# A change to a kernel

A Trainium2 kernel in raw Bass. Each change is traced through the code before it is run; then its result is given, and at the end why.

## The inputs

From the reference program:

~~~python
kernel_name = 'mk_xattn_seq_d2_seqx_r2_f949a3'
~~~

The reference program's inputs, by name, type and shape:

~~~text
x: float32 [8, 100, 640]
ctx_2048: float32 [8, 722, 1024]
fside_S_0: float32 [100]
L0_xattn_Wq: float32 [640, 640]
L0_xattn_Wk: float32 [640, 1024]
L0_xattn_Wv: float32 [640, 1024]
L0_xattn_Wk_ip: float32 [640, 1024]
L0_xattn_Wv_ip: float32 [640, 1024]
L0_xattn_Wo: float32 [640, 640]
L0_xattn_bo: float32 [640]
L1_xattn_Wq: float32 [640, 640]
L1_xattn_Wk: float32 [1024, 640]
L1_xattn_Wv: float32 [1024, 640]
L1_xattn_Wk_ip: float32 [1024, 640]
L1_xattn_Wv_ip: float32 [1024, 640]
L1_xattn_Wout: float32 [640, 640]
L1_xattn_bout: float32 [640]
~~~

## The kernel

This version passes the check below. Parts that the changes do not touch are left out, as marked.

~~~python
from contextlib import ExitStack
import concourse.bass as bass
import numpy as np
from concourse import mybir
ALU = mybir.AluOpType
ACT = mybir.ActivationFunctionType
AX = mybir.AxisListType
F32 = mybir.dt.float32
F32R = mybir.dt.float32r
F16 = mybir.dt.float16
BF16 = mybir.dt.bfloat16
I32 = mybir.dt.int32
RMAX = bass.bass_isa.ReduceOp.max
P = 128
B, S, C, CC = 8, 100, 640, 1024
TOK = 722
H, D = 20, 32
TEXT = 77
IP = TOK - TEXT
LAYERS = 2
HG = P // D
G = H // HG
KT = CC // P
CT = C // P
KEY = 108
NIP = -(-IP // KEY)
NT = 1 + NIP
TP = TEXT + 1
IPP = KEY * NIP
HALF = IPP // 2
LAST = IP - KEY * (NIP - 1)
TOKP = TP + IPP
Q4 = HG * S
VS = 3 * D + 2
PW = Q4 + 32
MT = B * S // 2
STEPS = B * G
EARLY = 2
SC = float(D) ** -0.5
SEM = 0.5
TINY = 1e-30
TOP = 2.0 ** 14
EXP_BITS = 0x7F800000
LOWEST = -3.0e38
def xattn_pair_kernel(nc, ctx_d, x_d, w_d, wq_d, wo_d, bias_d, mask_d, const_d, x1_d, out_d):
    with ExitStack() as stack:
        def sb(name, shape, dt):
            return stack.enter_context(nc.sbuf_tensor(name, shape, dt))
        def psum(name, shape, dt=F32):
            return stack.enter_context(nc.psum_tensor(name, shape, dt))
        def sem(name):
            return stack.enter_context(nc.semaphore(name))
        w_hi = sb("w_hi", [P, 4, KT, C], F16)
        w_lo = sb("w_lo", [P, 4, KT, C], F16)
        c_hi = sb("c_hi", [P, KT, TOKP], F16)
        c_lo = sb("c_lo", [P, KT, TOKP], F16)
        raw = sb("raw", [P, KT * TOKP], F32)
        ctx_raw = raw[:, :].rearrange("p (k t) -> p k t", k=KT)
        xh = raw[:, 0:CT * MT].rearrange("p (c t) -> p c t", c=CT)
        wq = raw[:, CT * MT:CT * MT + CT * C].rearrange("p (k n) -> p k n", k=CT)
        qo = sb("qo", [P, CT, B * S], F32)
        work = sb("work", [P, 2744 + TOKP + 512 + 3 * Q4], F32)
        w_raw = work[:, 0:KT * C]
        vst = work[:, 0:2744].bitcast(BF16).rearrange("p (b t h v) -> p b t h v", b=2, t=NT, h=HG)
        vT = work[:, 2744:2744 + TOKP]
        v_rest = work[:, 2744 + TOKP:2744 + TOKP + 512]
        prob = work[:, 2744 + TOKP + 512:2744 + TOKP + 512 + 3 * Q4].rearrange("p (r q) -> p r q", r=3)
        pwork = sb("pwork", [P, CT * C], F32)
        wo = pwork[:, :].rearrange("p (k n) -> p k n", k=CT)
        sel_raw = pwork[:, 0:2 * KEY]
        p_hi = pwork[:, 0:NT * PW // 2].bitcast(F16).rearrange("p (t q) -> p t q", t=NT)
        p_lo = pwork[:, NT * PW // 2:NT * PW].bitcast(F16).rearrange("p (t q) -> p t q", t=NT)
        k_hi = sb("k_hi", [P, 2, IPP], F32R)
        k_lo = sb("k_lo", [P, 2, IPP], F32R)
        kt32 = sb("kt32", [P, G, TP], F32)
        kt_hi = sb("kt_hi", [P, G, TP], F32R)
        kt_lo = sb("kt_lo", [P, G, TP], F32R)
        q_row = sb("q_row", [P, CT, S], F32)
        qbd = sb("qbd", [P, HG, S], F32)
        q_hi = sb("q_hi", [P, HG, S], F32R)
        q_lo = sb("q_lo", [P, HG, S], F32R)
# ... lines 82 to 88 left out
        bias = sb("bias", [P, LAYERS, CT], F32)
        mask = sb("mask", [S, LAYERS], F32)
        mx = sb("mx", [S, P], F32)
        semq = sb("semq", [S, 2, HALF], F32)
        semk = sb("semk", [KEY, NIP, S], F32)
        ti = sb("ti", [P, 2, HALF], F32)
        pT = sb("pT", [TEXT, S], F32)
        acc = sb("acc", [S, 2, HG, D], F32)
        den = sb("den", [S, 2, HG], F32)
        wscale = sb("wscale", [P, 4], F32)
        winv = sb("winv", [P, 4], F32)
        cs = sb("cs", [P, 8], F32)
        cparts = sb("cparts", [P, KT], F32)
        ws = sb("ws", [P, 4], F32)
# ... lines 103 to 107 left out
        rows = psum("rows", [P, 2, 512])
        st = psum("st", [P, 2, 512])
        pv = psum("pv", [P, 2, 512])
        banks = (bankA, bankB)
        const_in, sel_ok = sem("const_in"), sem("sel_ok")
        w_in, w_chain, w_high, w_low = sem("w_in"), sem("w_chain"), sem("w_high"), sem("w_low")
        ctx_parts = sem("ctx_parts")
        ctx_in, ctx_chain, ctx_high, ctx_low = sem("ctx_in"), sem("ctx_chain"), sem("ctx_high"), sem("ctx_low")
        wq_in, wo_in, xh_in = sem("wq_in"), sem("wo_in"), sem("xh_in")
        x1_out, y_out = sem("x1_out"), sem("y_out")
        lin_full, q_evac, out_evac = sem("lin_full"), sem("q_evac"), sem("out_evac")
        row_full, row_free = sem("row_full"), sem("row_free")
# ... lines 120 to 123 left out
        qrow_ok, qbd_ok, q_high, q_low = sem("qrow_ok"), sem("qbd_ok"), sem("q_high"), sem("q_low")
        s_full, sadd, p_high, p_low = sem("s_full"), sem("sadd"), sem("p_high"), sem("p_low")
        pv_full, pv_read, norm, o_sum = sem("pv_full"), sem("pv_read"), sem("norm"), sem("o_sum")
        probs, pads, inv_ok = sem("probs"), sem("pads"), sem("inv_ok")
        PRIMED = (s_full, pv_full, p_high, p_low, row_free, vt_full, v_res, v_parts, q_low, pv_read, qrow_ok)
        def after(eng, s, n):
            eng.wait_ge(s, n + 1 if s in PRIMED else n)
        def row_uses(l, last):
            names = [(n, 0) for n in ("logit", "ti", "pT", "semq", "semk")] if l else []
            for g in range(G):
                names += [(n, g) for n in ("max0", "max1", "max2", "max3", "shift")]
                if g:
                    names.append(("oT", g - 1))
                if g == G - 3 and not (l and last):
                    names.append(("cmax", g))
            return names + ([] if last else [("kt", 0)]) + [("oT", G - 1)]
        USES = [1 + (B - 1) * len(row_uses(l, False)) + len(row_uses(l, True)) for l in range(LAYERS)]
        def is_last(i):
            return isinstance(i, int) and i == B - 1
        def row_use(l, i, name, g=0):
            if name == "kt" and isinstance(i, int):
                return sum(USES[:l])
            return i * len(row_uses(l, False)) + (sum(USES[:l]) + 1 + row_uses(l, is_last(i)).index((name, g)))
        def step(l, i, g):
            return i * G + (l * STEPS + g)
        block = stack.enter_context(nc.Block())
        @block.sync
        def _(sp):
            sp.dma_start(const[:], const_d[:, 0:P + 3 * HG]).then_inc(const_in, 16)
            sp.dma_start(sel_raw, const_d[:, P + 3 * HG:]).then_inc(const_in, 16)
            sp.dma_start(bias[:], bias_d).then_inc(const_in, 16)
            sp.dma_start(mask[:], mask_d).then_inc(const_in, 16)
            sp.dma_start(raw[:], ctx_d[0]).then_inc(ctx_in, 16)
            def linear_half(l, half, first):
                sp.dma_start(xh, (x1_d if l == LAYERS else x_d)[half]).then_inc(xh_in, 16)
            for l in range(LAYERS):
                sp.wait_ge(ctx_low, KT * (l * B + 1))
                sp.dma_start(wq, wq_d[l]).then_inc(wq_in, 16)
                for half in range(2):
                    if half:
                        sp.wait_ge(q_evac, CT * (2 * l + 1))
                        if l:
                            sp.wait_ge(x1_out, 16)
                    sp.dma_start(xh, x_d[half]).then_inc(xh_in, 16)
                    if l == 1:
                        if half == 0:
                            after(sp, pv_full, STEPS)
                            sp.dma_start(wo, wo_d[0]).then_inc(wo_in, 16)
                        sp.wait_ge(out_evac, CT * (half + 1))
                        sp.dma_start(x1_d[half], xh).then_inc(x1_out, 16)
                sp.wait_ge(q_evac, CT * 2 * (l + 1))
                if l:
                    sp.wait_ge(x1_out, 32)
                with sp.Fori(0, B - l) as i:
                    sp.wait_ge(ctx_low, i * KT + KT * (l * B + 1))
                    sp.dma_start(raw[:], ctx_d[bass.ds(i + 1, 1)].rearrange("o p n -> (o p) n")).then_inc(ctx_in, 16)
            sp.wait_ge(ctx_low, KT * LAYERS * B)
            sp.dma_start(xh, x1_d[0]).then_inc(xh_in, 16)
            after(sp, pv_full, LAYERS * STEPS)
            sp.dma_start(wo, wo_d[1]).then_inc(wo_in, 16)
            for half in range(2):
                if half:
                    sp.wait_ge(y_out, 16)
                    sp.dma_start(xh, x1_d[1]).then_inc(xh_in, 16)
                sp.wait_ge(out_evac, CT * (half + 3))
                sp.dma_start(out_d[half], xh).then_inc(y_out, 16)
            sp.wait_ge(y_out, 32)
        @block.tensor
        def _(pe):
            lin = [0]
            def linear(weight, src, half, evac_of):
                for c in range(CT):
                    n = lin[0]
                    if c >= 2:
                        pe.wait_ge(evac_of, CT * half + c - 1)
                    for k in range(CT):
                        mm = nc.tensor.matmul(banks[n % 2][:, 0:MT], weight[:, k, c * P:(c + 1) * P], src(k),
                                              start=(k == 0), stop=(k == CT - 1))
                    mm.then_inc(lin_full, 1)
                    lin[0] += 1
            def out_phase(l):
                for half in range(2):
                    pe.wait_ge(wo_in, 16 * (l + 1))
                    pe.wait_ge(q_evac, CT * (2 * (l + 1) + (half if l == 0 else 0)))
                    if half and l == 1:
                        pe.wait_ge(out_evac, CT * 3)
                    linear(wo, lambda k: qo[:, k, half * MT:(half + 1) * MT], 2 * l + half, out_evac)
                    if l == 0:
                        q_half(1, half)
            def q_half(l, half):
                pe.wait_ge(wq_in, 16 * (l + 1))
                if l:
                    pe.wait_ge(out_evac, CT * (half + 1))
                else:
                    pe.wait_ge(xh_in, 16 * (half + 1))
                    if half:
                        pe.wait_ge(q_evac, CT)
                linear(wq, lambda k: xh[:, k, :], 2 * l + half, q_evac)
            def pairs(out, hi_lo_w, hi_lo_x, ks=range(KT), each_k=None):
                for k in ks:
                    if each_k:
# ... lines 225 to 229 left out
            def weights(w, g):
                return [lambda k, t=t: t[:, w, k, g * P:(g + 1) * P] for t in (w_hi, w_lo)]
            def tokens(a, b):
                return [lambda k, t=t: t[:, k, a:b] for t in (c_hi, c_lo)]
            def k_text(l, i):
                after(pe, row_free, row_use(l, i, "kt"))
                for g in range(G):
                    mm = pairs(rows[:, 0, g * TP:(g + 1) * TP], weights(0, g), tokens(0, TP))
                mm.then_inc(row_full, 1)
# ... lines 239 to 328 left out
            def o_turn(l, i, g):
                pe.wait_ge(o_sum, step(l, i, g) + 1)
                after(pe, row_free, row_use(l, i, "oT", g))
                nc.tensor.transpose(rows[:, 0, 0:S], acc[:, 0].rearrange("s h d -> s (h d)"),
                                    ident[0:S, 0:S]).then_inc(row_full, 1)
            def project(l, i, g):
                return {
                    "K0": lambda: k_unit(l, i, g, 0), "K1": lambda: k_unit(l, i, g, 1),
                    "K1a": lambda: k_unit(l, i, g, 1, range(0, KT // 2)),
                    "K1b": lambda: k_unit(l, i, g, 1, range(KT // 2, KT)),
                    "V0a": lambda: v_unit(l, i, g, 0, 0), "V0b": lambda: v_unit(l, i, g, 0, 1),
                    "V1a": lambda: v_unit(l, i, g, 1, 0), "V1b": lambda: v_unit(l, i, g, 1, 1),
                    "T0": lambda: v_turn(l, i, g, 0), "T1": lambda: v_turn(l, i, g, 1),
                    "PVa": lambda: weigh(l, i, g - 2, 0), "PVb": lambda: weigh(l, i, g - 2, 1),
                }
# ... lines 344 to 360 left out
                after(pe, row_free, row_use(l, i, "semq"))
# ... lines 362 to 365 left out
                after(pe, row_free, row_use(l, i, "semk"))
# ... lines 367 to 371 left out
            FIRST = {0: ("K0", "K1", "V0a", "V0b", "V1a", "V1b", "T0", "T1"),
                     1: ("V0b", "V1a", "V1b", "", "", "", "T0", "T1")}
            MIDDLE = ("K0", "PVa PVb", "K1", "V0a", "V0b", "V1a V1b", "T0", "T1")
            LAST_STEP = ("", "", "PVa", "", "PVb", "", "", "")
            def row(l, i):
                for g in range(G):
                    unit = project(l, i, g + 1)
                    places = [names.split() for names in
                              (FIRST[l] if g == 0 else LAST_STEP if g == G - 1 else MIDDLE)]
                    def fill(place):
                        for name in places[place]:
                            unit[name]()
                    if g == G - 1 and not is_last(i):
                        places[6], places[7] = ["K0"], ["K1"]
                    if l and g == 0:
                        semantic(l, i, unit)
                    for h in range(HG):
                        fill(h)
                        max_scores(l, i, g, h)
                    fill(4)
                    max_turn(l, i, g)
                    score_tile(l, i, g, 0), score_tile(l, i, g, 1)
                    add_shift(l, i, g, 0), add_shift(l, i, g, 1)
                    if 0 < g < G - 1:
                        o_turn(l, i, g - 1)
                    for j in range(2, NT):
                        if j == 4 and g == G - 3 and not (l and is_last(i)):
                            context_turn(l, i)
                        if j % 2 == 0:
                            fill(5 + (j - 2) // 2)
                        score_tile(l, i, g, j)
                        add_shift(l, i, g, j)
                o_turn(l, i, G - 2)
                if is_last(i):
                    weigh(l, i, G - 1, 0), weigh(l, i, G - 1, 1)
                    o_turn(l, i, G - 1)
                else:
                    k_text(l, i)
                    weigh(l, i, G - 1, 0), weigh(l, i, G - 1, 1)
                    for name in ("V0a", "V0b", "V1a", "T0", "V1b"):
                        unit[name]()
                    o_turn(l, i, G - 1)
                    unit["T1"]()
            pe.wait_ge(const_in, 64)
            for half in range(2):
                q_half(0, half)
            for l in range(LAYERS):
                pe.wait_ge(w_low, 8 * (l + 1))
                pe.wait_ge(q_evac, 2 * CT * (l + 1))
                pe.wait_ge(sel_ok, 2)
                pe.wait_ge(pads, l + 1)
                first = project(l, -1, G)
                first["K0"](), first["K1"]()
                k_text(l, -1)
                for name in ("V0a", "V0b", "V1a", "T0", "V1b", "T1"):
                    first[name]()
                with pe.Fori(0, B - 1) as i:
                    row(l, i)
                row(l, B - 1)
                after(pe, row_free, row_use(l, B - 1, "oT", G - 1) + 1)
                out_phase(l)
        @block.scalar
        def _(act):
            def load_weight(l, w):
                if w or l:
                    act.wait_ge(w_low, 2 * (4 * l + w))
                if l and w == 0:
                    after(act, pv_full, l * STEPS)
                act.dma_start(w_raw, w_d[l * 4 + w]).then_inc(w_in, 16)
            def split_weight(l, w):
                act.wait_ge(w_chain, 6 * (4 * l + w) + 6)
                for n in range(2):
                    a, b = n * KT // 2, (n + 1) * KT // 2
                    nc.scalar.activation(w_hi[:, w, a:b, :].rearrange("p k c -> p (k c)"), w_raw[:, a * C:b * C],
                                         ACT.Copy, scale=wscale[:, w:w + 1]).then_inc(w_high, 1)
            def split_context(k):
                nc.scalar.activation(c_hi[:, k, :], ctx_raw[:, k, :], ACT.Copy, scale=cs[:, 4:5]).then_inc(ctx_high, 1)
            def q_half(l, half):
                for c in range(CT):
                    n = (CT * half + c) if l == 0 else 2 * CT + 2 * CT * half + CT + c
                    act.wait_ge(lin_full, n + 1)
                    nc.scalar.activation(qo[:, c, half * MT:(half + 1) * MT], banks[n % 2][:, 0:MT],
                                         ACT.Copy).then_inc(q_evac, 1)
            def k_text(l, i):
                act.wait_ge(row_full, row_use(l, i, "kt") + 1)
                after(act, s_full, i * G * NT + (l * STEPS + G) * NT)
                nc.scalar.activation(kt32[:].rearrange("p g t -> p (g t)"), rows[:, 0, 0:G * TP], ACT.Copy,
                                     scale=inv[:, 0:1]).then_inc(row_free, 1)
                after(act, row_free, row_use(l, i, "kt") + 1)
                nc.scalar.activation(kt_hi[:], kt32[:], ACT.Copy).then_inc(kt_high, 1)
            def k_unit(l, i, g, c):
                u = step(l, i, g)
                act.wait_ge(k_full, 2 * u + (c + 1))
                if g == G and c == 0:
                    act.wait_ge(inv_ok, i + (l * B + 2))
# ... lines 467 to 506 left out
            def o_turn(l, i, g):
                act.wait_ge(row_full, row_use(l, i, "oT", g) + 1)
                nc.scalar.activation(qo[:, g, bass.ds(i * S, S)], rows[:, 0, 0:S], ACT.Copy).then_inc(row_free, 1)
            def project(l, i, g):
                return (lambda: k_unit(l, i, g, 0), lambda: k_unit(l, i, g, 1), lambda: v_unit(l, i, g, 0),
                        lambda: v_unit(l, i, g, 1), lambda: v_turn(l, i, g, 0), lambda: v_turn(l, i, g, 1))
            def nothing():
                return (lambda: None,) * 6
            def new_units(l, i):
                k0, k1, v0, v1, t0, t1 = project(l, i, G)
                k0(), k1()
                k_text(l, i)
                v0(), t0(), v1()
                if not isinstance(i, int):
                    o_turn(l, i, G - 1)
                t1()
# ... lines 523 to 558 left out
                    o_turn(l, i, G - 1)
                else:
                    new_units(l, i)
            load_weight(0, 0)
            act.wait_ge(ctx_chain, 6)
            for k in range(KT):
                split_context(k)
            for w in range(4):
                split_weight(0, w)
                if w < 3:
                    load_weight(0, w + 1)
                if w == 0:
                    q_half(0, 0)
                if w == 1:
                    q_half(0, 1)
            for l in range(LAYERS):
                new_units(l, -1)
                with act.Fori(0, B - 1) as i:
                    row(l, i)
                row(l, B - 1)
                if l == 0:
                    load_weight(1, 0)
                    q_half(1, 0)
                    split_weight(1, 0)
                    load_weight(1, 1)
                    split_weight(1, 1)
                    load_weight(1, 2)
                    q_half(1, 1)
                    split_weight(1, 2)
                    load_weight(1, 3)
                    split_weight(1, 3)
        @block.gpsimd
        def _(pool):
            def all_max(ap, chain, n):
                pool.wait_ge(chain, n)
                nc.gpsimd.partition_all_reduce(ap[:, 1:2], ap[:, 0:1], P, RMAX).then_inc(chain, 1)
            def ones_and_pads(l):
                for b in range(2):
                    nc.gpsimd.memset(vst[:, b, :, :, 3 * D:VS].rearrange("p t h v -> p (t h) v"), 1.0)
                for p in (p_hi, p_lo):
                    last = nc.gpsimd.memset(p[:, :, Q4:PW], 0.0)
                last.then_inc(pads, 1)
            def q_spread(l, i, g):
                t = step(l, i, g)
                after(pool, q_low, t)
                if g == G:
                    if l and not isinstance(i, int):
                        pool.wait_ge(row_full, row_use(l, i, "logit") + 1)
                    nc.gpsimd.tensor_copy(q_row[:], qo[:, :, bass.ds(i * S + S, S)]).then_inc(qrow_ok, 1)
                    after(pool, qrow_ok, i + (l * B + 2))
                nc.gpsimd.tensor_tensor(qbd[:], q_row[:, g % G, :].unsqueeze(1).to_broadcast([P, HG, S]),
                                        hmask.unsqueeze(2).to_broadcast([P, HG, S]), ALU.mult).then_inc(qbd_ok, 1)
            def v_turn(l, i, g, c):
                u = step(l, i, g)
                after(pool, v_res, 2 * u + (c + 1))
                a, b = (0, 4) if c == 0 else (4, NT)
                n = (b - a) * HG
                rest = v_rest[0:KEY, 0:n * D].rearrange("p (n d) -> p n d", d=D)
                one = ones[0:KEY, 0:1].unsqueeze(2).to_broadcast([KEY, n, D])
                mid, low = (vst[0:KEY, g % G % 2, a:b, :, m * D:(m + 1) * D].rearrange("p t h d -> p (t h) d")
                            for m in (1, 2))
                nc.gpsimd.tensor_tensor(mid, rest, one, ALU.mult).then_inc(v_mid, 1)
                pool.wait_ge(v_mid, 2 * u + (c + 1))
                nc.gpsimd.tensor_tensor(low, rest, mid, ALU.subtract).then_inc(v_parts, 1)
            def new_units(l, i):
                q_spread(l, i, G)
                v_turn(l, i, G, 0), v_turn(l, i, G, 1)
            def row(l, i):
                for g in range(1, G):
                    q_spread(l, i, g)
                    v_turn(l, i, g, 0), v_turn(l, i, g, 1)
                if not is_last(i):
                    new_units(l, i)
            for n, s in enumerate(PRIMED):
                nc.gpsimd.memset(primer[:, n:n + 1], 0.0).then_inc(s, 1)
            all_max(cs, ctx_chain, 1)
            for l in range(LAYERS):
                for w in range(4):
                    all_max(ws, w_chain, 6 * (4 * l + w) + 1)
                pool.wait_ge(w_low, 8 * (l + 1))
                pool.wait_ge(sel_ok, 2)
                if l:
                    pool.wait_ge(out_evac, 2 * CT)
                ones_and_pads(l)
                pool.wait_ge(q_evac, 2 * CT * (l + 1))
                new_units(l, -1)
                with pool.Fori(0, B - 1) as i:
                    row(l, i)
                row(l, B - 1)
        @block.vector
        def _(dve):
            def scale_chain(ap, chain, base, s_out, inv_out):
                dve.wait_ge(chain, base + 2)
                nc.vector.tensor_scalar(ap[:, 2:3], ap[:, 1:2], TINY, None, ALU.max).then_inc(chain, 1)
                dve.wait_ge(chain, base + 3)
                nc.vector.tensor_scalar(ap[:, 3:4].bitcast(I32), ap[:, 2:3].bitcast(I32), EXP_BITS, None,
                                        ALU.bitwise_and).then_inc(chain, 1)
                dve.wait_ge(chain, base + 4)
                nc.vector.tensor_scalar(inv_out, ap[:, 3:4], 1.0 / TOP, None, ALU.mult).then_inc(chain, 1)
                dve.wait_ge(chain, base + 5)
                nc.vector.reciprocal(s_out, inv_out).then_inc(chain, 1)
            def weight(l, w):
                n = 4 * l + w
                dve.wait_ge(w_in, 16 * (n + 1))
                nc.vector.tensor_reduce(ws[:, 0:1], w_raw, AX.X, ALU.max, apply_absolute_value=True).then_inc(w_chain, 1)
                scale_chain(ws, w_chain, 6 * n, wscale[:, w:w + 1], winv[:, w:w + 1])
                for m in range(2):
                    a, b = m * KT // 2, (m + 1) * KT // 2
                    dve.wait_ge(w_high, 2 * n + m + 1)
                    nc.vector.scalar_tensor_tensor(w_lo[:, w, a:b, :].rearrange("p k c -> p (k c)"), w_raw[:, a * C:b * C],
                                                   wscale[:, w:w + 1], w_hi[:, w, a:b, :].rearrange("p k c -> p (k c)"),
                                                   ALU.mult, ALU.subtract).then_inc(w_low, 1)
            def context_part(n, k):
                if k == 0:
                    dve.wait_ge(ctx_in, n * 16 + 16)
                nc.vector.tensor_reduce(cparts[:, k:k + 1], ctx_raw[:, k, :], AX.X, ALU.max,
                                        apply_absolute_value=True).then_inc(ctx_parts, 1)
            def context_max(n):
                dve.wait_ge(ctx_parts, n * KT + KT)
                nc.vector.tensor_reduce(cs[:, 0:1], cparts[:], AX.X, ALU.max).then_inc(ctx_chain, 1)
            def context_turn(l, i):
                dve.wait_ge(row_full, row_use(l, i, "cmax", G - 3) + 1)
                nc.vector.tensor_reduce(cs[:, 1:2], rows[:, 0, 0:P], AX.X, ALU.max).then_inc(ctx_chain, 1)
                dve.wait_ge(ctx_chain, i * 6 + (6 * (l * B + 1) + 2))
                nc.vector.tensor_copy(cs[:, 6:7], cs[:, 1:2]).then_inc(row_free, 1)
            def context_scale(n):
                scale_chain(cs, ctx_chain, n * 6, cs[:, 4:5], cs[:, 5:6])
            def split_context(n, k):
                dve.wait_ge(ctx_high, n * KT + (k + 1))
                nc.vector.scalar_tensor_tensor(c_lo[:, k, :], ctx_raw[:, k, :], cs[:, 4:5], c_hi[:, k, :],
                                               ALU.mult, ALU.subtract).then_inc(ctx_low, 1)
            def out_half(l, half):
                dve.wait_ge(xh_in, 16 * (2 * (l + 1) + half + 1))
                for c in range(CT):
                    n = 2 * CT + (2 * CT * half if l == 0 else 4 * CT + CT * half) + c
                    dve.wait_ge(lin_full, n + 1)
                    nc.vector.scalar_tensor_tensor(xh[:, c, :], banks[n % 2][:, 0:MT], bias[:, l, c:c + 1], xh[:, c, :],
                                                   ALU.add, ALU.add).then_inc(out_evac, 1)
            def k_text(l, i):
                dve.wait_ge(kt_high, i + (l * B + 2))
                nc.vector.tensor_tensor(kt_lo[:], kt32[:], kt_hi[:].bitcast(F32), ALU.subtract).then_inc(kt_low, 1)
            def k_unit(l, i, g, c):
                u = step(l, i, g)
                dve.wait_ge(k_high, 2 * u + (c + 1))
                a, b = c * HALF, (c + 1) * HALF
                nc.vector.scalar_tensor_tensor(k_lo[:, g % G % 2, a:b], banks[c][:, 0:HALF], inv[:, 1:2],
                                               k_hi[:, g % G % 2, a:b].bitcast(F32), ALU.mult, ALU.subtract).then_inc(k_low, 1)
            def v_turn(l, i, g, c):
                u = step(l, i, g)
# ... lines 708 to 711 left out
                nc.vector.tensor_tensor(v_rest[0:KEY, 0:n * P].rearrange("p (n d) -> p n d", d=D),
                                        banks[c][0:KEY, 0:n * P].rearrange("p (n d) -> p n d", d=D),
                                        vst[0:KEY, g % G % 2, a:b, :, 0:D].rearrange("p t h d -> p (t h) d"),
                                        ALU.subtract).then_inc(v_res, 1)
            def q_low_part(l, i, g):
                dve.wait_ge(q_high, step(l, i, g) + 1)
                nc.vector.tensor_tensor(q_lo[:], qbd[:], q_hi[:].bitcast(F32), ALU.subtract).then_inc(q_low, 1)
            def maxima(l, i, g, h):
                dve.wait_ge(row_full, row_use(l, i, f"max{h}", g) + 1)
                if l and h and g == G - 1:
                    after(dve, row_free, row_use(l, i, f"max{h}", g))
                src = proj if g == G - 1 and h % 2 else rows
                nc.vector.tensor_reduce(mx[:, h:h + 1], src[0:S, 0, HALF:HALF + TP], AX.X, ALU.max)
                if l:
                    last = nc.vector.tensor_tensor_reduce(out=ti[0:S], in0=src[0:S, :, 0:HALF], in1=semq[:], scale=1.0,
                                                          scalar=LOWEST, op0=ALU.add, op1=ALU.max,
                                                          accum_out=mx[:, HG + h:HG + h + 1])
                else:
                    last = nc.vector.tensor_reduce(mx[:, HG + h:HG + h + 1], src[0:S, :, 0:HALF], AX.XY, ALU.max)
                last.then_inc(row_free, 1)
            def shift_build(l, i, g):
                dve.wait_ge(row_full, row_use(l, i, "shift", g) + 1)
                after(dve, s_full, step(l, i, g) * NT)
                nc.vector.tensor_tensor(shift[:], rows[:, 0, 0:S].unsqueeze(1).to_broadcast([P, HG, S]),
                                        nmask.unsqueeze(2).to_broadcast([P, HG, S]), ALU.mult).then_inc(row_free, 1)
            def add_semantic(l, i, g, j):
                t = step(l, i, g)
# ... lines 739 to 766 left out
            def project(l, i, g):
                return (lambda: k_unit(l, i, g, 0), lambda: k_unit(l, i, g, 1), lambda: v_turn(l, i, g, 0),
                        lambda: v_turn(l, i, g, 1))
# ... lines 770 to 774 left out
            def new_units(l, i):
                k0, k1, t0, t1 = project(l, i, G)
                k0(), k1()
                k_text(l, i)
                if not isinstance(i, int):
                    normalise(l, i, G - 1)
                t0(), t1()
            def semantic(l, i, k0, k1):
                dve.wait_ge(row_full, row_use(l, i, "logit") + 1)
                nc.vector.tensor_reduce(sm[:, 0:1], rows[0:S, 0, 0:TEXT], AX.X, ALU.max).then_inc(probs, 1)
                dve.wait_ge(probs, i * 5 + 1)
                nc.vector.tensor_scalar(sm[:, 1:2], sm[:, 0:1], -SC, None, ALU.mult).then_inc(probs, 1)
                q_low_part(l, i, 0)
                after(dve, row_free, row_use(l, i, "logit") + 1)
                nc.vector.tensor_reduce(sm[:, 2:3], mx[:, 0:TEXT], AX.X, ALU.add).then_inc(probs, 1)
                dve.wait_ge(probs, i * 5 + 3)
                nc.vector.reciprocal(sm[:, 3:4], sm[:, 2:3]).then_inc(probs, 1)
                dve.wait_ge(probs, i * 5 + 4)
                nc.vector.tensor_scalar(mx[:, 0:TEXT], mx[:, 0:TEXT], sm[:, 3:4], None, ALU.mult).then_inc(probs, 1)
                k0()
                dve.wait_ge(row_full, row_use(l, i, "ti") + 1)
                nc.vector.tensor_scalar(ti[0:TP], rows[0:TP, :, 0:HALF], cs[0:TP, 5:6], cs[0:TP, 5:6],
                                        ALU.mult, ALU.mult).then_inc(row_free, 1)
                dve.wait_ge(row_full, row_use(l, i, "pT") + 1)
                nc.vector.tensor_copy(pT[:], rows[0:TEXT, 0, 0:S]).then_inc(row_free, 1)
                dve.wait_ge(row_full, row_use(l, i, "semq") + 1)
                nc.vector.tensor_scalar(semq[:], rows[0:S, :, 0:HALF], SEM, None, ALU.mult).then_inc(row_free, 1)
                k1()
                dve.wait_ge(row_full, row_use(l, i, "semk") + 1)
                nc.vector.tensor_scalar(semk[:].rearrange("p (b t) q -> p b (t q)", b=2),
                                        rows[0:KEY, :, 0:NIP // 2 * S], SEM, None, ALU.mult).then_inc(row_free, 1)
            def row(l, i):
                for g in range(G):
# ... lines 808 to 855 left out
            dve.wait_ge(const_in, 64)
            nc.vector.tensor_copy(sel[:].rearrange("p a k -> p (a k)"), sel_raw).then_inc(sel_ok, 1)
            nc.vector.memset(mx[:], 0.0).then_inc(sel_ok, 1)
            for k in range(KT):
                context_part(0, k)
            context_max(0)
            context_scale(0)
            for k in range(KT):
                split_context(0, k)
            for l in range(LAYERS):
                for w in range(4):
                    if l and w % 2 == 0:
                        out_half(0, w // 2)
                    weight(l, w)
                dve.wait_ge(w_chain, 24 * (l + 1))
                if l:
                    dve.wait_ge(ctx_low, KT * (B + 1))
                new_scale(l, -1)
                new_units(l, -1)
                with dve.Fori(0, B - 1) as i:
                    row(l, i)
                row(l, B - 1)
            for half in range(2):
                out_half(1, half)
def kernel(x, ctx_2048, fside_S_0, L0_xattn_Wq, L0_xattn_Wk, L0_xattn_Wv, L0_xattn_Wk_ip, L0_xattn_Wv_ip,
           L0_xattn_Wo, L0_xattn_bo, L1_xattn_Wq, L1_xattn_Wk, L1_xattn_Wv, L1_xattn_Wk_ip, L1_xattn_Wv_ip,
           L1_xattn_Wout, L1_xattn_bout):
# ... lines 883 to 914 left out
    ins = [nc.dram_tensor(n, a.shape, mybir.dt.from_np(a.dtype), kind="ExternalInput").ap() for n, a in arrays.items()]
    x1 = nc.dram_tensor("x1_dram", (2, P, CT, MT), F32, kind="Internal").ap()
    out = nc.dram_tensor("out_dram", (2, P, CT, MT), F32, kind="ExternalOutput").ap()
# ... lines 918 to 921 left out
~~~

## The check

Each version is built for the chip and then run in the instruction-level simulator with its race detector on. The run must end, and the outputs must be finite and agree with the reference within bounds. A version can fail by a data race, a semaphore race, a deadlock, NaN or inf, wrong values, a read of memory that it has not written, or a refusal by the build. The simulator fills memory that was never written with NaN and refuses most reads of bytes that still belong to an earlier tile.

## Change 1, to the kernel above

~~~diff
--- before.py
+++ after.py
@@ -35,6 +35,10 @@
 PW = Q4 + 32
 MT = B * S // 2
 STEPS = B * G
+QK = KT // 4
+QW = QK * C
+SLOTS = 6
+ORDER = (1, 0, 2, 3)
 EARLY = 2
 SC = float(D) ** -0.5
 SEM = 0.5
@@ -56,26 +60,31 @@
         c_lo = sb("c_lo", [P, KT, TOKP], F16)
         raw = sb("raw", [P, KT * TOKP], F32)
         ctx_raw = raw[:, :].rearrange("p (k t) -> p k t", k=KT)
-        xh = raw[:, 0:CT * MT].rearrange("p (c t) -> p c t", c=CT)
-        wq = raw[:, CT * MT:CT * MT + CT * C].rearrange("p (k n) -> p k n", k=CT)
         qo = sb("qo", [P, CT, B * S], F32)
         work = sb("work", [P, 2744 + TOKP + 512 + 3 * Q4], F32)
-        w_raw = work[:, 0:KT * C]
+        slots = [work[:, n * QW:(n + 1) * QW] for n in range(4)]
+        slots += [raw[:, CT * C + n * QW:CT * C + (n + 1) * QW] for n in range(2)]
         vst = work[:, 0:2744].bitcast(BF16).rearrange("p (b t h v) -> p b t h v", b=2, t=NT, h=HG)
         vT = work[:, 2744:2744 + TOKP]
         v_rest = work[:, 2744 + TOKP:2744 + TOKP + 512]
         prob = work[:, 2744 + TOKP + 512:2744 + TOKP + 512 + 3 * Q4].rearrange("p (r q) -> p r q", r=3)
         pwork = sb("pwork", [P, CT * C], F32)
         wo = pwork[:, :].rearrange("p (k n) -> p k n", k=CT)
-        sel_raw = pwork[:, 0:2 * KEY]
+        wqs = [wo, raw[:, 0:CT * C].rearrange("p (k n) -> p k n", k=CT)]
         p_hi = pwork[:, 0:NT * PW // 2].bitcast(F16).rearrange("p (t q) -> p t q", t=NT)
         p_lo = pwork[:, NT * PW // 2:NT * PW].bitcast(F16).rearrange("p (t q) -> p t q", t=NT)
         k_hi = sb("k_hi", [P, 2, IPP], F32R)
         k_lo = sb("k_lo", [P, 2, IPP], F32R)
+        extra = sb("extra", [P, 2 * IPP + NIP * S + CT * S], F32)
+        xh = extra[:, 0:CT * MT].rearrange("p (c t) -> p c t", c=CT)
+        semq = extra[0:S, 0:IPP].rearrange("p (b t) -> p b t", b=2)
+        ti = extra[:, IPP:2 * IPP].rearrange("p (b t) -> p b t", b=2)
+        semk = extra[0:KEY, 2 * IPP:2 * IPP + NIP * S].rearrange("p (t q) -> p t q", t=NIP)
+        q_row = extra[:, 2 * IPP + NIP * S:].rearrange("p (c q) -> p c q", c=CT)
         kt32 = sb("kt32", [P, G, TP], F32)
+        sel_raw = kt32[:].rearrange("p g t -> p (g t)")[:, 0:2 * KEY]
         kt_hi = sb("kt_hi", [P, G, TP], F32R)
         kt_lo = sb("kt_lo", [P, G, TP], F32R)
-        q_row = sb("q_row", [P, CT, S], F32)
         qbd = sb("qbd", [P, HG, S], F32)
         q_hi = sb("q_hi", [P, HG, S], F32R)
         q_lo = sb("q_lo", [P, HG, S], F32R)
@@ -89,13 +98,11 @@
         bias = sb("bias", [P, LAYERS, CT], F32)
         mask = sb("mask", [S, LAYERS], F32)
         mx = sb("mx", [S, P], F32)
-        semq = sb("semq", [S, 2, HALF], F32)
-        semk = sb("semk", [KEY, NIP, S], F32)
-        ti = sb("ti", [P, 2, HALF], F32)
         pT = sb("pT", [TEXT, S], F32)
         acc = sb("acc", [S, 2, HG, D], F32)
         den = sb("den", [S, 2, HG], F32)
         wscale = sb("wscale", [P, 4], F32)
+        wparts = sb("wparts", [P, 2, 4], F32)
         winv = sb("winv", [P, 4], F32)
         cs = sb("cs", [P, 8], F32)
         cparts = sb("cparts", [P, KT], F32)
@@ -110,6 +117,7 @@
         pv = psum("pv", [P, 2, 512])
         banks = (bankA, bankB)
         const_in, sel_ok = sem("const_in"), sem("sel_ok")
+        w_parts = sem("w_parts")
         w_in, w_chain, w_high, w_low = sem("w_in"), sem("w_chain"), sem("w_high"), sem("w_low")
         ctx_parts = sem("ctx_parts")
         ctx_in, ctx_chain, ctx_high, ctx_low = sem("ctx_in"), sem("ctx_chain"), sem("ctx_high"), sem("ctx_low")
@@ -144,6 +152,8 @@
             if name == "kt" and isinstance(i, int):
                 return sum(USES[:l])
             return i * len(row_uses(l, False)) + (sum(USES[:l]) + 1 + row_uses(l, is_last(i)).index((name, g)))
+        def slot(l, n):
+            return slots[(n + (4 if l else 0)) % SLOTS]
         def step(l, i, g):
             return i * G + (l * STEPS + g)
         block = stack.enter_context(nc.Block())
@@ -154,16 +164,17 @@
             sp.dma_start(bias[:], bias_d).then_inc(const_in, 16)
             sp.dma_start(mask[:], mask_d).then_inc(const_in, 16)
             sp.dma_start(raw[:], ctx_d[0]).then_inc(ctx_in, 16)
-            def linear_half(l, half, first):
-                sp.dma_start(xh, (x1_d if l == LAYERS else x_d)[half]).then_inc(xh_in, 16)
             for l in range(LAYERS):
-                sp.wait_ge(ctx_low, KT * (l * B + 1))
-                sp.dma_start(wq, wq_d[l]).then_inc(wq_in, 16)
+                if l:
+                    sp.wait_ge(ctx_low, KT * (B + 1))
+                sp.dma_start(wqs[l], wq_d[l]).then_inc(wq_in, 16)
                 for half in range(2):
                     if half:
                         sp.wait_ge(q_evac, CT * (2 * l + 1))
                         if l:
                             sp.wait_ge(x1_out, 16)
+                    elif l:
+                        after(sp, s_full, STEPS * NT)
                     sp.dma_start(xh, x_d[half]).then_inc(xh_in, 16)
                     if l == 1:
                         if half == 0:
@@ -172,14 +183,12 @@
                         sp.wait_ge(out_evac, CT * (half + 1))
                         sp.dma_start(x1_d[half], xh).then_inc(x1_out, 16)
                 sp.wait_ge(q_evac, CT * 2 * (l + 1))
-                if l:
-                    sp.wait_ge(x1_out, 32)
+                sp.wait_ge(w_low, 16 * (l + 1))
                 with sp.Fori(0, B - l) as i:
                     sp.wait_ge(ctx_low, i * KT + KT * (l * B + 1))
                     sp.dma_start(raw[:], ctx_d[bass.ds(i + 1, 1)].rearrange("o p n -> (o p) n")).then_inc(ctx_in, 16)
-            sp.wait_ge(ctx_low, KT * LAYERS * B)
+            after(sp, pv_full, LAYERS * STEPS)
             sp.dma_start(xh, x1_d[0]).then_inc(xh_in, 16)
-            after(sp, pv_full, LAYERS * STEPS)
             sp.dma_start(wo, wo_d[1]).then_inc(wo_in, 16)
             for half in range(2):
                 if half:
@@ -218,7 +227,7 @@
                     pe.wait_ge(xh_in, 16 * (half + 1))
                     if half:
                         pe.wait_ge(q_evac, CT)
-                linear(wq, lambda k: xh[:, k, :], 2 * l + half, q_evac)
+                linear(wqs[l], lambda k: xh[:, k, :], 2 * l + half, q_evac)
             def pairs(out, hi_lo_w, hi_lo_x, ks=range(KT), each_k=None):
                 for k in ks:
                     if each_k:
@@ -416,15 +425,17 @@
             for half in range(2):
                 q_half(0, half)
             for l in range(LAYERS):
-                pe.wait_ge(w_low, 8 * (l + 1))
+                pe.wait_ge(w_low, 16 * l + 4)
                 pe.wait_ge(q_evac, 2 * CT * (l + 1))
+                first = project(l, -1, G)
+                first["K0"](), first["K1"]()
+                pe.wait_ge(w_low, 16 * l + 8)
+                k_text(l, -1)
+                pe.wait_ge(w_low, 16 * l + 16)
+                for name in ("V0a", "V0b", "V1a", "T0", "V1b", "T1"):
+                    first[name]()
                 pe.wait_ge(sel_ok, 2)
                 pe.wait_ge(pads, l + 1)
-                first = project(l, -1, G)
-                first["K0"](), first["K1"]()
-                k_text(l, -1)
-                for name in ("V0a", "V0b", "V1a", "T0", "V1b", "T1"):
-                    first[name]()
                 with pe.Fori(0, B - 1) as i:
                     row(l, i)
                 row(l, B - 1)
@@ -432,22 +443,24 @@
                 out_phase(l)
         @block.scalar
         def _(act):
-            def load_weight(l, w):
-                if w or l:
-                    act.wait_ge(w_low, 2 * (4 * l + w))
-                if l and w == 0:
-                    after(act, pv_full, l * STEPS)
-                act.dma_start(w_raw, w_d[l * 4 + w]).then_inc(w_in, 16)
-            def split_weight(l, w):
-                act.wait_ge(w_chain, 6 * (4 * l + w) + 6)
-                for n in range(2):
-                    a, b = n * KT // 2, (n + 1) * KT // 2
-                    nc.scalar.activation(w_hi[:, w, a:b, :].rearrange("p k c -> p (k c)"), w_raw[:, a * C:b * C],
+            def load_quarter(l, n):
+                if n >= SLOTS:
+                    act.wait_ge(w_low, 16 * l + n - SLOTS + 1)
+                w, q = ORDER[n // 4], n % 4
+                act.dma_start(slot(l, n), w_d[l * 4 + w][:, q * QW:(q + 1) * QW]).then_inc(w_in, 16)
+            def split_weight(l, m):
+                w = ORDER[m]
+                act.wait_ge(w_chain, 6 * (4 * l + m) + 6)
+                for n in range(4 * m, 4 * m + 4):
+                    a = n % 4 * QK
+                    nc.scalar.activation(w_hi[:, w, a:a + QK, :].rearrange("p k c -> p (k c)"), slot(l, n),
                                          ACT.Copy, scale=wscale[:, w:w + 1]).then_inc(w_high, 1)
+                    if n + 5 < 16:
+                        load_quarter(l, n + 5)
             def split_context(k):
                 nc.scalar.activation(c_hi[:, k, :], ctx_raw[:, k, :], ACT.Copy, scale=cs[:, 4:5]).then_inc(ctx_high, 1)
-            def q_half(l, half):
-                for c in range(CT):
+            def q_tiles(l, half, tiles):
+                for c in tiles:
                     n = (CT * half + c) if l == 0 else 2 * CT + 2 * CT * half + CT + c
                     act.wait_ge(lin_full, n + 1)
                     nc.scalar.activation(qo[:, c, half * MT:(half + 1) * MT], banks[n % 2][:, 0:MT],
@@ -559,34 +572,37 @@
                     o_turn(l, i, G - 1)
                 else:
                     new_units(l, i)
-            load_weight(0, 0)
+            for n in range(4):
+                load_quarter(0, n)
             act.wait_ge(ctx_chain, 6)
             for k in range(KT):
                 split_context(k)
-            for w in range(4):
-                split_weight(0, w)
-                if w < 3:
-                    load_weight(0, w + 1)
-                if w == 0:
-                    q_half(0, 0)
-                if w == 1:
-                    q_half(0, 1)
+            act.wait_ge(ctx_low, KT)
+            load_quarter(0, 4)
+            split_weight(0, 0)
+            q_tiles(0, 0, range(CT))
+            split_weight(0, 1)
+            q_tiles(0, 1, range(2))
+            split_weight(0, 2)
+            q_tiles(0, 1, range(2, CT))
+            split_weight(0, 3)
             for l in range(LAYERS):
                 new_units(l, -1)
                 with act.Fori(0, B - 1) as i:
                     row(l, i)
                 row(l, B - 1)
                 if l == 0:
-                    load_weight(1, 0)
-                    q_half(1, 0)
+                    act.wait_ge(ctx_low, KT * (B + 1))
+                    after(act, pv_full, STEPS)
+                    for n in range(5):
+                        load_quarter(1, n)
                     split_weight(1, 0)
-                    load_weight(1, 1)
+                    q_tiles(1, 0, range(1))
                     split_weight(1, 1)
-                    load_weight(1, 2)
-                    q_half(1, 1)
+                    q_tiles(1, 0, range(1, CT))
                     split_weight(1, 2)
-                    load_weight(1, 3)
                     split_weight(1, 3)
+                    q_tiles(1, 1, range(CT))
         @block.gpsimd
         def _(pool):
             def all_max(ap, chain, n):
@@ -604,7 +620,7 @@
                 if g == G:
                     if l and not isinstance(i, int):
                         pool.wait_ge(row_full, row_use(l, i, "logit") + 1)
-                    nc.gpsimd.tensor_copy(q_row[:], qo[:, :, bass.ds(i * S + S, S)]).then_inc(qrow_ok, 1)
+                    nc.gpsimd.tensor_copy(q_row, qo[:, :, bass.ds(i * S + S, S)]).then_inc(qrow_ok, 1)
                     after(pool, qrow_ok, i + (l * B + 2))
                 nc.gpsimd.tensor_tensor(qbd[:], q_row[:, g % G, :].unsqueeze(1).to_broadcast([P, HG, S]),
                                         hmask.unsqueeze(2).to_broadcast([P, HG, S]), ALU.mult).then_inc(qbd_ok, 1)
@@ -635,12 +651,12 @@
             for l in range(LAYERS):
                 for w in range(4):
                     all_max(ws, w_chain, 6 * (4 * l + w) + 1)
-                pool.wait_ge(w_low, 8 * (l + 1))
-                pool.wait_ge(sel_ok, 2)
+                pool.wait_ge(w_low, 16 * (l + 1))
+                pool.wait_ge(q_evac, 2 * CT * (l + 1))
                 if l:
                     pool.wait_ge(out_evac, 2 * CT)
+                    pool.wait_ge(x1_out, 32)
                 ones_and_pads(l)
-                pool.wait_ge(q_evac, 2 * CT * (l + 1))
                 new_units(l, -1)
                 with pool.Fori(0, B - 1) as i:
                     row(l, i)
@@ -657,17 +673,37 @@
                 nc.vector.tensor_scalar(inv_out, ap[:, 3:4], 1.0 / TOP, None, ALU.mult).then_inc(chain, 1)
                 dve.wait_ge(chain, base + 5)
                 nc.vector.reciprocal(s_out, inv_out).then_inc(chain, 1)
-            def weight(l, w):
-                n = 4 * l + w
-                dve.wait_ge(w_in, 16 * (n + 1))
-                nc.vector.tensor_reduce(ws[:, 0:1], w_raw, AX.X, ALU.max, apply_absolute_value=True).then_inc(w_chain, 1)
-                scale_chain(ws, w_chain, 6 * n, wscale[:, w:w + 1], winv[:, w:w + 1])
-                for m in range(2):
-                    a, b = m * KT // 2, (m + 1) * KT // 2
-                    dve.wait_ge(w_high, 2 * n + m + 1)
-                    nc.vector.scalar_tensor_tensor(w_lo[:, w, a:b, :].rearrange("p k c -> p (k c)"), w_raw[:, a * C:b * C],
-                                                   wscale[:, w:w + 1], w_hi[:, w, a:b, :].rearrange("p k c -> p (k c)"),
-                                                   ALU.mult, ALU.subtract).then_inc(w_low, 1)
+            def weight_part(l, n):
+                dve.wait_ge(w_in, 16 * (16 * l + n + 1))
+                nc.vector.tensor_reduce(wparts[:, n // 4 % 2, n % 4:n % 4 + 1], slot(l, n), AX.X, ALU.max,
+                                        apply_absolute_value=True).then_inc(w_parts, 1)
+            def weight_scale(l, m):
+                w = ORDER[m]
+                dve.wait_ge(w_parts, 16 * l + 4 * m + 4)
+                nc.vector.tensor_reduce(ws[:, 0:1], wparts[:, m % 2], AX.X, ALU.max).then_inc(w_chain, 1)
+                scale_chain(ws, w_chain, 6 * (4 * l + m), wscale[:, w:w + 1], winv[:, w:w + 1])
+            def weight_low(l, n):
+                w, a = ORDER[n // 4], n % 4 * QK
+                dve.wait_ge(w_high, 16 * l + n + 1)
+                nc.vector.scalar_tensor_tensor(w_lo[:, w, a:a + QK, :].rearrange("p k c -> p (k c)"), slot(l, n),
+                                               wscale[:, w:w + 1], w_hi[:, w, a:a + QK, :].rearrange("p k c -> p (k c)"),
+                                               ALU.mult, ALU.subtract).then_inc(w_low, 1)
+            def weight(l, m, tiles=()):
+                tiles = iter(tiles)
+                def tile():
+                    for half, c in tiles:
+                        return out_tile(0, half, c)
+                weight_part(l, 4 * m), weight_part(l, 4 * m + 1)
+                tile()
+                weight_part(l, 4 * m + 2)
+                tile()
+                weight_part(l, 4 * m + 3)
+                weight_scale(l, m)
+                tile()
+                weight_low(l, 4 * m), weight_low(l, 4 * m + 1)
+                tile()
+                weight_low(l, 4 * m + 2), weight_low(l, 4 * m + 3)
+                tile()
             def context_part(n, k):
                 if k == 0:
                     dve.wait_ge(ctx_in, n * 16 + 16)
@@ -687,13 +723,12 @@
                 dve.wait_ge(ctx_high, n * KT + (k + 1))
                 nc.vector.scalar_tensor_tensor(c_lo[:, k, :], ctx_raw[:, k, :], cs[:, 4:5], c_hi[:, k, :],
                                                ALU.mult, ALU.subtract).then_inc(ctx_low, 1)
-            def out_half(l, half):
+            def out_tile(l, half, c):
                 dve.wait_ge(xh_in, 16 * (2 * (l + 1) + half + 1))
-                for c in range(CT):
-                    n = 2 * CT + (2 * CT * half if l == 0 else 4 * CT + CT * half) + c
-                    dve.wait_ge(lin_full, n + 1)
-                    nc.vector.scalar_tensor_tensor(xh[:, c, :], banks[n % 2][:, 0:MT], bias[:, l, c:c + 1], xh[:, c, :],
-                                                   ALU.add, ALU.add).then_inc(out_evac, 1)
+                n = 2 * CT + (2 * CT * half if l == 0 else 4 * CT + CT * half) + c
+                dve.wait_ge(lin_full, n + 1)
+                nc.vector.scalar_tensor_tensor(xh[:, c, :], banks[n % 2][:, 0:MT], bias[:, l, c:c + 1], xh[:, c, :],
+                                               ALU.add, ALU.add).then_inc(out_evac, 1)
             def k_text(l, i):
                 dve.wait_ge(kt_high, i + (l * B + 2))
                 nc.vector.tensor_tensor(kt_lo[:], kt32[:], kt_hi[:].bitcast(F32), ALU.subtract).then_inc(kt_low, 1)
@@ -723,7 +758,7 @@
                 src = proj if g == G - 1 and h % 2 else rows
                 nc.vector.tensor_reduce(mx[:, h:h + 1], src[0:S, 0, HALF:HALF + TP], AX.X, ALU.max)
                 if l:
-                    last = nc.vector.tensor_tensor_reduce(out=ti[0:S], in0=src[0:S, :, 0:HALF], in1=semq[:], scale=1.0,
+                    last = nc.vector.tensor_tensor_reduce(out=ti[0:S], in0=src[0:S, :, 0:HALF], in1=semq, scale=1.0,
                                                           scalar=LOWEST, op0=ALU.add, op1=ALU.max,
                                                           accum_out=mx[:, HG + h:HG + h + 1])
                 else:
@@ -798,10 +833,10 @@
                 dve.wait_ge(row_full, row_use(l, i, "pT") + 1)
                 nc.vector.tensor_copy(pT[:], rows[0:TEXT, 0, 0:S]).then_inc(row_free, 1)
                 dve.wait_ge(row_full, row_use(l, i, "semq") + 1)
-                nc.vector.tensor_scalar(semq[:], rows[0:S, :, 0:HALF], SEM, None, ALU.mult).then_inc(row_free, 1)
+                nc.vector.tensor_scalar(semq, rows[0:S, :, 0:HALF], SEM, None, ALU.mult).then_inc(row_free, 1)
                 k1()
                 dve.wait_ge(row_full, row_use(l, i, "semk") + 1)
-                nc.vector.tensor_scalar(semk[:].rearrange("p (b t) q -> p b (t q)", b=2),
+                nc.vector.tensor_scalar(semk.rearrange("p (b t) q -> p b (t q)", b=2),
                                         rows[0:KEY, :, 0:NIP // 2 * S], SEM, None, ALU.mult).then_inc(row_free, 1)
             def row(l, i):
                 for g in range(G):
@@ -860,23 +895,28 @@
                 context_part(0, k)
             context_max(0)
             context_scale(0)
+            for n in range(4):
+                weight_part(0, n)
+            weight_scale(0, 0)
             for k in range(KT):
                 split_context(0, k)
+            for n in range(4):
+                weight_low(0, n)
             for l in range(LAYERS):
-                for w in range(4):
-                    if l and w % 2 == 0:
-                        out_half(0, w // 2)
-                    weight(l, w)
+                for m in range(1 - l, 4):
+                    weight(l, m, [(m // 2, c) for c in range(CT)] if l and m in (0, 3) else ())
                 dve.wait_ge(w_chain, 24 * (l + 1))
                 if l:
                     dve.wait_ge(ctx_low, KT * (B + 1))
+                    dve.wait_ge(x1_out, 32)
                 new_scale(l, -1)
                 new_units(l, -1)
                 with dve.Fori(0, B - 1) as i:
                     row(l, i)
                 row(l, B - 1)
             for half in range(2):
-                out_half(1, half)
+                for c in range(CT):
+                    out_tile(1, half, c)
 def kernel(x, ctx_2048, fside_S_0, L0_xattn_Wq, L0_xattn_Wk, L0_xattn_Wv, L0_xattn_Wk_ip, L0_xattn_Wv_ip,
            L0_xattn_Wo, L0_xattn_bo, L1_xattn_Wq, L1_xattn_Wk, L1_xattn_Wv, L1_xattn_Wk_ip, L1_xattn_Wv_ip,
            L1_xattn_Wout, L1_xattn_bout):
~~~

### Trace

1. The diff in order.
- Constants: QK=2, QW=1280, SLOTS=6, ORDER=(1,0,2,3).
- Buffers: `slots` (four in `work`, two in `raw`); `wqs` (`pwork`, `raw`); `extra` holds `xh`, `semq`, `ti`, `semk`, `q_row`; `sel_raw` moves to `kt32`; new `wparts`.
- Semaphore `w_parts`; helper `slot`.
- Sync: changed waits around `wq`, `xh` and the `raw` reload.
- PE: `w_low` waits split 4/8/16; `sel_ok` and `pads` moved later.
- ACT: `load_quarter`, `split_weight` by quarters, `q_tiles`, new order.
- Pool: `w_low` 16(l+1), `x1_out` 32, no `sel_ok`.
- DVE: `weight_part`, `weight_scale`, `weight_low`, `out_tile`, new order.

2. Shapes. TOKP=726, so `raw` has 5808 columns and `work` 2744+726+512+1200=5182. Slots 0..3 end at 5120 in `work`. Slots 4 and 5 are `raw` 3200..4480 and 4480..5760. `extra` is 1296+600+500=2396; `xh` takes 0..2000, so it covers `semq`, `ti`, `semk` and 104 columns of `q_row`. `sel_raw` needs 216 of 390 columns. All views fit. Removed 500+648+600+648=2396 columns equal `extra`; growth is 32 bytes for `wparts`. The full sum includes unprinted tensors, so no total is formed.

3. Does `kt32` get overwritten while `sel_raw` is still needed? PE's first `k_text` no longer follows `sel_ok`. It follows `w_low` >= 8, incremented by DVE after its `tensor_copy(sel, sel_raw)` in the same FIFO; ACT writes `kt32` only after `row_full`. Closed by `pe.wait_ge(w_low, 16 * l + 8)`.

4. Are slots reused safely? Layer 0: quarter 6 goes to slot 0 behind `w_low` >= 1, which `weight_low(0,0)` raises after ACT's own read (`w_high`). Quarter 15 goes to slot 3 behind `w_low` >= 10, so quarter 9 is finished. Quarter 4 touches `raw`; `act.wait_ge(ctx_low, KT)` precedes it. Layer 1 starts at slot 4: 4,5,0,1,2, after `ctx_low` 72 and `pv_full` STEPS. The reload of `raw` waits for `w_low` 16(l+1). These orderings hold.

5. Can ACT and DVE block one another? `split_weight(0,0)`, n=3, loads quarter 8 behind `w_low` 3; DVE needs only `w_high` 3, already raised. In layer 1, m=0, DVE runs five half-0 tiles between quarters; PE's output phase needs `wo_in`, `q_evac` 10 and `out_evac` only. ACT's first `q_tiles(1, 0, range(1))` follows `out_evac` 5. The half-1 tiles at m=3 need `xh_in` 64, which needs `q_evac` 15 and `x1_out` 16; ACT has run `q_tiles(1,0,...)` to 15 before. No cycle appears.

6. `wparts` and chains. `w_parts` reaches 16l+4m+4 before `weight_scale(l,m)`; the `m % 2` halves alternate, with the reader on DVE itself. `w_chain` gains 6 per m, and Pool waits at 6(4l+w)+1. Counts match for m=0, 1 and 7 in all.

7. Is `extra` shared safely? Layer 1's first `xh` load waits `after(sp, s_full, STEPS * NT)`, past every layer-0 use of `q_row`. Pool and DVE wait `x1_out` 32 before new `q_row` and `semq` writes. The final `xh` load follows `pv_full`, which depends on that Pool work. `pads` in `pwork` follow `q_evac` 10 and, in layer 1, `out_evac` 10. Closed.

8. Does `w_in` still identify the quarter that landed? Before, `load_weight` waited `w_low` of the preceding weight before each DMA, so one transfer at most was in flight on `w_in`. Now ACT runs
`for n in range(4): load_quarter(0, n)`
and `if n >= SLOTS:` skips the wait for all four. Four DMAs to slots 0..3 each carry `.then_inc(w_in, 16)` with nothing between them. DVE's first part is
`dve.wait_ge(w_in, 16 * (16 * l + n + 1))`, that is `w_in` >= 16 for n=0, then reads slot 0.

9. Can that wait be met by other increments? The four DMAs add up to 64. The Trainium skill's DMA page says that a DMA's engines finish independently, that completion is not FIFO per issuing engine, and that with two DMAs in flight on one semaphore a wait for 16·(k+1) can pass before DMA k has landed, because the later one's increments fill the count. So `w_in` >= 16 can come from parts of several quarters while slot 0 is not loaded. The same holds at 32 and 48; only 64 is unambiguous for the first four.

10. Does another wait close it? Between the loads and `weight_part(0, 0)` DVE waits only on `const_in`, `ctx_in`, `ctx_parts`, `ctx_chain`; none depends on `w_in`. Issuing from one queue gives issue order, not completion order. Later trips repeat it: quarter 5 is issued without a wait on quarter 4's arrival, and layer 1 issues five together before DVE waits 16·17. The other semaphores avoid this: `const_in` collects four DMAs but is waited for only at 64, and `xh_in`, `ctx_in`, `x1_out` and `y_out` have one transfer in flight at each intermediate wait.

11. Weighing. Buffer overlays, slot reuse, chain counts and the deadlock check close. The fault is at the start of the kernel, on every schedule: an intermediate wait on `w_in` with four transfers outstanding. It would be reported as a wait that different increments can meet; the unordered read of slot 0 is its consequence. The residual doubt is whether the detector treats one issuing queue as ordered, which the printed lines do not settle. The forecast is a semaphore race on `w_in`.

Verdict before the run: it fails with a semaphore race (chance of passing: 20 in 100).

### Result

The version failed with a semaphore race.

~~~text
SemaphoreRace: DVE (I-8808) waits for semaphore $103 w_in >= 16, which can be met by Activation (I-6654) (incremented it to 16) and also by Activation (I-6657) (incremented it to 64): on hardware the wait may pass after either.
~~~

## Trying a fix

Steps 8 to 10 found this fault: DVE's w_in >= 16 can be met by Activation's I-6654 or, at 64, by I-6657. A repair can give each slot its own semaphore, numbered by quarter 16 * l + n, and thereby keep the loads overlapped.

~~~diff
--- before.py
+++ after.py
@@ -119,5 +119,6 @@
         const_in, sel_ok = sem("const_in"), sem("sel_ok")
         w_parts = sem("w_parts")
-        w_in, w_chain, w_high, w_low = sem("w_in"), sem("w_chain"), sem("w_high"), sem("w_low")
+        w_in = [sem(f"w_in{n}") for n in range(SLOTS)]
+        w_chain, w_high, w_low = sem("w_chain"), sem("w_high"), sem("w_low")
         ctx_parts = sem("ctx_parts")
         ctx_in, ctx_chain, ctx_high, ctx_low = sem("ctx_in"), sem("ctx_chain"), sem("ctx_high"), sem("ctx_low")
@@ -448,5 +449,5 @@
                     act.wait_ge(w_low, 16 * l + n - SLOTS + 1)
                 w, q = ORDER[n // 4], n % 4
-                act.dma_start(slot(l, n), w_d[l * 4 + w][:, q * QW:(q + 1) * QW]).then_inc(w_in, 16)
+                act.dma_start(slot(l, n), w_d[l * 4 + w][:, q * QW:(q + 1) * QW]).then_inc(w_in[(16 * l + n) % SLOTS], 16)
             def split_weight(l, m):
                 w = ORDER[m]
@@ -675,5 +676,5 @@
                 nc.vector.reciprocal(s_out, inv_out).then_inc(chain, 1)
             def weight_part(l, n):
-                dve.wait_ge(w_in, 16 * (16 * l + n + 1))
+                dve.wait_ge(w_in[(16 * l + n) % SLOTS], 16 * ((16 * l + n) // SLOTS + 1))
                 nc.vector.tensor_reduce(wparts[:, n // 4 % 2, n % 4:n % 4 + 1], slot(l, n), AX.X, ALU.max,
                                         apply_absolute_value=True).then_inc(w_parts, 1)
~~~

Quarter N = 16 * l + n uses semaphore N % 6, waited at 16 * (N // 6 + 1); the layer 1 offset of 4 equals 16 % 6. Quarter N + 6 is issued after w_low covers N, or after layer 0 has ended, so one transfer is in flight per semaphore. Five more semaphores are needed. A second fault hidden by the first, in the overlays or in left-out lines, is the main risk; the printed waits appear to close them. Chance of passing: 85 in 100.

The patched version passed the check.

The pass confirms that six semaphores, one per slot, end the race and that no second fault shows; the patched version was not run on a chip. It cures the fault: each count now stands for one landed quarter, and no order between transfers is added, so the overlapping loads stay. It gives up nothing of the change but takes five more semaphores.

## Why change 1 failed

The rule comes from the message and from the Trainium skill's DMA page: a wait on a semaphore is unsafe while a DMA that it does not count may raise the semaphore before the wait has passed and before the DMAs that it counts have landed. Before the change, `act.wait_ge(w_low, 2 * (4 * l + w))` held back each load until the weight before it had been consumed, so one transfer at a time could raise `w_in`.

A chip could be harmed: the page reports stale data on trn2, in one test program, when a later DMA's engine increments fill the count.

The trace in hindsight. Steps 8 and 9 decided it, with the right cause. Step 9's total of 64 and its "only 64 is unambiguous for the first four" recount correctly, since quarter 4 is issued after `ctx_low` 8.

Step 5 is false in "PE's output phase needs `wo_in`, `q_evac` 10 and `out_evac` only": `CT * (2 * (l + 1) + (half if l == 0 else 0))` gives 10 for half 0 but 15 for half 1. ACT reaches 15 in `q_tiles(1, 0, range(1, CT))`, so no cycle follows, and the patched version ran to the end.

Step 7 rests partly on left-out lines, such as the increments of `s_full` and `pv_full`. Step 11's doubt is settled for this wait: the checker does not take the increments of these DMAs on `w_in` as ordered by their one issuing queue.

To carry over. When a serial load is split into several DMAs issued ahead on one semaphore, check every wait below the total in flight: unless each transfer that the wait does not count is issued after the wait, or after the counted transfers have landed, its increments can meet the wait. One semaphore per buffer slot, with reuse gated on consumption, removes the ambiguity.
